# A change to a kernel

A Trainium2 kernel in raw Bass. Each change is traced through the code before it is run; then its result is given, and at the end why.

## The inputs

The reference program's inputs, by name, type and shape:

~~~text
L0_attn_hidden_states: float32 [1, 2048, 128]
L0_attn_w_attn: float32 [128, 384]
L0_attn_b_attn: float32 [384]
L0_attn_w_proj: float32 [128, 128]
L0_attn_b_proj: float32 [128]
L0_ffn_w_gate: float32 [352, 128]
L0_ffn_w_up: float32 [352, 128]
L0_ffn_w_down: float32 [128, 352]
~~~

## The kernel

This version passes the check below. Parts that the changes do not touch are left out, as marked.

~~~python
from contextlib import ExitStack
import concourse.bass as bass
from concourse import mybir
F32 = mybir.dt.float32
BF16 = mybir.dt.bfloat16
I32 = mybir.dt.int32
ALU = mybir.AluOpType
ACT = mybir.ActivationFunctionType
AX_X = mybir.AxisListType.X
P = 128
S, D = 2048, 128
NT = S // P
NH = 16
HD = D // NH
SCALE = float(HD) ** -0.5
GQ = 512
NG = S // GQ
# ... lines 18 to 30 stand in the diff
FFN_BANK = 3
WORK = 3
WORK_BANK = 4
OUT_BANK = 7
# ... lines 35 to 51 stand in the diff
POOL_NS, POOL_START = 1.95, 330
SILU_VEC, SILU_POOL = 3900, 3300
SLACK = 4000
def plan():
# ... lines 56 to 58 left out
    for u, (g, hq) in enumerate(units):
        for a in range(TPG):
            for j in range(4):
                for c in range(g, NG):
                    work = TPG - a if c == g else TPG
# ... lines 64 to 68 left out
    order, pair_vec = [], []
# ... lines 70 to 81 left out
        for (x0, y0), (x1, y1) in zip(corners, corners[1:]):
# ... lines 83 to 85 left out
    def some_maxes(goal):
        nonlocal i, ahead, vec_time, rows_at
        while i < len(maxes) and (ahead < goal or maxes[i][1] == 0):
            item, work = maxes[i]
            i += 1
            if item[0] == "parts":
                stages[0:0] = [("parts", item[1], k) for k in range(PARTS_STAGES)]
                continue
            if rows_at is not None and i >= rows_at[0]:
                order.append(rows_at[1])
                rows_at = None
            order.append(item)
            ahead += work
            vec_time += VEC_START + VEC_NS * P * work
            flush(False)
# ... lines 101 to 138 left out
    for n, w in enumerate(head_work):
        while len(at) < NT and passed >= FFN_AT + FFN_GAP * len(at):
            at.append(n)
# ... lines 142 to 158 stand in the diff
            done += head_work[n]
            order.append(("st", n))
# ... lines 161 to 193 left out
def build(nc, x, w_attn, b_attn, w_proj, b_proj, w_gate, w_up, w_down, out):
    units, steps, order, pair_vec = plan()
    max_items = [o for o in order if o[0] == "max"]
    max_no = {o: n for n, o in enumerate(max_items)}
# ... lines 198 to 210 left out
    def parts_of(u):
        g, hq = units[u]
        return g, hq, len(range(g, NG))
    with ExitStack() as ctx:
        def sb(name, shape, dt):
            return ctx.enter_context(nc.sbuf_tensor(name, shape, dt))
        def sem(name):
            return ctx.enter_context(nc.semaphore(name))
        psum = ctx.enter_context(nc.psum_tensor("psum", [P, 8, 512], F32))
        xin = sb("xin", [P, NT, D], F32)
# ... lines 221 to 228 stand in the diff
        dist = sb("dist", [P, S], F32)
        invd = sb("invd", [P, S // P + 1], F32)
        vaug = sb("vaug", [P, NT, VC * NH + 32 - VC], F32)
        xnT = sb("xnT", [P, S], F32)
# ... lines 233 to 238 left out
        wa = sb("wa", [P, 3 * D], F32)
# ... lines 240 to 242 left out
        wdT = sb("wdT", [P, 3, D], F32)
        bqk = sb("bqk", [P, 2], F32)
        brow = sb("brow", [1, 2 * D], F32)
# ... lines 246 to 251 stand in the diff
        amax = sb("amax", [P, NB], F32)
# ... lines 253 to 278 stand in the diff
        xn_ready = sem("xn_ready")
        xnT_psum = sem("xnT_psum")
        xnT_ready = sem("xnT_ready")
        qkv_psum = sem("qkv_psum")
        qk_f32 = sem("qk_f32")
        part1_ready = sem("part1_ready")
        rest1_ready = sem("rest1_ready")
# ... lines 286 to 301 stand in the diff
        wT_ready = sem("wT_ready")
        gu_psum = sem("gu_psum")
# ... lines 304 to 320 left out
        mT_ready = sem("mT_ready")
        mrow_loaded = [sem(f"mrow_loaded{i}") for i in range(2)]
# ... lines 323 to 336 left out
        def work_bank(n):
            return WORK_BANK + n % WORK
        def qkv_bank(ci):
            return 4 if ci == 0 else 0
        def score_bank(e):
            return e % SB
# ... lines 343 to 346 left out
        gate_psum = psum[:, FFN_BANK, 0:F]
        famax = psum[:, FFN_BANK, F:F + F // BLK]
# ... lines 349 to 380 stand in the diff
                sp.dma_start(xw[:, o:o + 2 * P].rearrange("p (t k) -> p t k", t=2),
                             w[0:2 * P, :].rearrange("(t p) k -> p t k", p=P)).then_inc(w_loaded, 16)
# ... lines 383 to 431 stand in the diff
                    sp.wait_ge(down_used, TPG * (o[1] + 1))
                    sp.dma_start(out_t[:, TPG * g:TPG * (g + 1), :],
                                 xin[:, TPG * g:TPG * (g + 1), :]).then_inc(stored, 16)
            sp.wait_ge(stored, 16 * NG)
# ... lines 436 to 493 stand in the diff
                if o[0] == "minor":
                    u = o[1]
# ... lines 496 to 503 left out
                if o[0] == "quant":
# ... lines 505 to 511 left out
                    g_.tensor_tensor(v.rearrange("p (a b) -> p a b", b=BLK), v.rearrange("p (a b) -> p a b", b=BLK),
                                     fsc[:].rearrange("p (a o) -> p a o", o=1).to_broadcast([P, F // BLK, BLK]),
                                     ALU.mult).then_inc(hq_ready, 1)
# ... lines 515 to 542 stand in the diff
                        ins = a_.activation(
                            vaug[:, TPG * c + a, 0:VC * NH].rearrange("p (h e) -> p h e", e=VC)[:, :, 0:HD],
# ... lines 545 to 550 stand in the diff
                    bank = work_bank(work_no[o])
                    if m < 2:
                        a_.activation((wgT, wuT)[m][:], psum[:, bank, 0:F], ACT.Identity).then_inc(wT_ready, 1)
# ... lines 554 to 557 left out
                if o[0] == "xqT":
                    c = o[1]
                    act.wait_ge(xqT_psum, c + 1)
                    a_.activation(xqT[:, GQ * c:GQ * (c + 1)], psum[:, work_bank(work_no[o]), :],
                                  ACT.Identity).then_inc(xqT_ready, 1)
# ... lines 563 to 569 stand in the diff
                    a_.activation(fbuf[:, 1], psum[:, work_bank(work_no[o]), 0:F], ACT.Identity).then_inc(up_copied, 1)
                if o[0] == "curve":
# ... lines 572 to 588 left out
                if o[0] == "st":
                    e = o[1]
                    p = e // 2
                    _, _, _, n = head(e)
# ... lines 593 to 598 stand in the diff
                    a_.activation(bank if pair_vec[p] else slot(p)[:, e % 2, 0:n], bank,
                                  ACT.Exp, scale=SCALE).then_inc(exp_done, 1)
                if o[0] == "rows":
                    u = o[1]
                    act.wait_ge(mT_psum, u + 1)
                    if u >= 2:
                        act.wait_ge(mrow_loaded[u % 2], 16 * PARTS * (u // 2))
# ... lines 606 to 611 stand in the diff
                    if g >= 1:
                        act.wait_ge(proj_psum, g)
                    a_.activation(attT, psum[:, work_bank(work_no[o]), :], ACT.Identity).then_inc(attT_ready, 1)
# ... lines 615 to 621 left out
        def _(vec):
            v_ = nc.vector
            count = [0]
            def seq(ins):
                count[0] += 1
                ins.then_inc(vec_seq, 1)
                vec.wait_ge(vec_seq, count[0])
# ... lines 629 to 682 stand in the diff
                    up, v, h = (fbuf[:, m] for m in range(1, 4))
                    c = up
                    fb = F // BLK
                    hb = h.rearrange("p (a b) -> p a b", b=BLK)
                    if k == 0:
                        vec.wait_ge(curve_ready, 2 * i + 2)
                        vec.wait_ge(up_copied, i + 1)
                        ins = v_.scalar_tensor_tensor(out=gate_psum, in0=v, scalar=1.0, in1=gate_psum,
# ... lines 691 to 693 left out
                    if k == 1:
                        ins = v_.scalar_tensor_tensor(out=gate_psum, in0=gate_psum, scalar=0.5, in1=h,
                                                      op0=ALU.mult, op1=ALU.mult)
                    if k == 2:
                        ins = v_.tensor_tensor(h, gate_psum, up, ALU.mult)
# ... lines 699 to 704 left out
                    if k == 6:
                        ins = v_.scalar_tensor_tensor(out=v.rearrange("p (a b) -> p a b", b=BLK), in0=hb,
# ... lines 707 to 721 left out
                if o[0] == "max":
                    _, u, a, j, c = o
# ... lines 724 to 729 left out
                if o[0] == "parts":
                    _, u, k = o
# ... lines 732 to 739 left out
                    else:
                        if u >= 2:
                            vec.wait_ge(mT_psum, u - 1)
                        v_.tensor_reduce(mpart[:, s, :, 0], mxp[:, s, :, 0:nc_].rearrange("p (a j) c -> p a j c", j=4),
                                         AX_X, ALU.max, negate=True).then_inc(mneg_ready, 1)
                if o[0] == "weigh" and pair_vec[o[1] // 2]:
                    e = o[1]
# ... lines 747 to 753 stand in the diff
                    v_.tensor_tensor(slot(p)[:, e % 2, 0:n], psum[:, score_bank(e), 0:n], weights(d, n),
                                     ALU.mult).then_inc(weighed_vec, 1)
                if o[0] == "norm":
                    u = o[1]
                    g, hq, _ = parts_of(u)
# ... lines 759 to 769 left out
                if o[0] == "add":
# ... lines 771 to 775 left out
                    projected = psum[:, work_bank(work_no[("project", o[1])]), :].rearrange("p (t d) -> p t d", d=D)
                    v_.tensor_tensor(res, projected, res,
                                     ALU.add).then_inc(fin_ready, 1)
# ... lines 779 to 792 stand in the diff
                kind, which = work_items[n - WORK][0:2]
                if kind == "max":
# ... lines 795 to 807 left out
                else:
                    pe.wait_ge(fin_ready, which + 1)
# ... lines 810 to 819 stand in the diff
                        mm(psum[:, bank + t, :], wa[:, D * t:D * (t + 1)], xnT[:, GQ * c:GQ * (c + 1)],
                           start=True, stop=True).then_inc(qkv_psum, 1)
# ... lines 822 to 829 left out
                if o[0] in ("wT", "xqT"):
                    i = o[1]
# ... lines 832 to 851 stand in the diff
                    t = TILES[i]
                    if i == 0:
# ... lines 854 to 868 left out
                if o[0] == "down":
# ... lines 870 to 873 left out
                    mm(down_out, ones[:], brow[:, D:2 * D], start=False, stop=True).then_inc(down_psum, 1)
                if o[0] == "max":
# ... lines 876 to 887 stand in the diff
                        pe.wait_ge(qk_f32, 2)
# ... lines 889 to 896 stand in the diff
                if o[0] == "rows":
# ... lines 898 to 901 left out
                    rows = psum[0:4 * PARTS, work_bank(w), 0:GQ // 2].bitcast(BF16)
# ... lines 903 to 906 left out
                if o[0] == "st":
                    e = o[1]
                    u, b, d, n = head(e)
                    g, hq, _ = parts_of(u)
# ... lines 911 to 915 left out
                    if b == NT - 1 and e % 4 == 0:
                        pe.wait_ge(mrow_loaded[u % 2], 16 * PARTS * (u // 2 + 1))
                    if e >= SB and pair_vec[(e - SB) // 2]:
# ... lines 919 to 926 stand in the diff
                    ins.then_inc(st_psum, 1)
                if o[0] == "pv":
                    _, u, b = o
                    g, hq, _ = parts_of(u)
# ... lines 931 to 941 left out
                if o[0] == "close":
                    u = o[1]
                    bank = work_bank(work_no[o])
# ... lines 945 to 950 left out
                if o[0] == "turn":
                    g = o[1]
                    bank = work_bank(work_no[o])
# ... lines 954 to 958 left out
                if o[0] == "project":
                    g = o[1]
                    bank = work_bank(work_no[o])
# ... lines 962 to 970 left out
def kernel(**inputs):
# ... lines 972 to 977 left out
    for name in _INS:
        a = _np.ascontiguousarray(inputs[name])
        arrays[f"in_{name}_dram"] = a
        args.append(nc.dram_tensor(f"in_{name}_dram", a.shape, _mybir.dt.from_np(a.dtype), kind="ExternalInput").ap())
# ... lines 982 to 988 left out
~~~

## The check

Each version is built for the chip and then run in the instruction-level simulator with its race detector on. The run must end, and the outputs must be finite and agree with the reference within bounds. A version can fail by a data race, a semaphore race, a deadlock, NaN or inf, wrong values, a read of memory that it has not written, or a refusal by the build. The simulator fills memory that was never written with NaN and refuses most reads of bytes that still belong to an earlier tile. The race detector takes semaphore waits and drains, with what follows from them, as order. Queue order serves between TensorE's matmuls and transposes, except in the row-tile case below; on another engine it does not order a compute instruction's write after an earlier compute instruction's read, whatever the distance. It also counts as data races, when nothing orders them, two engines on one PSUM bank and 32-partition quadrant, reads included; two matmuls from different row tiles of one tiling mode into one bank and quadrant; and two Pool instructions in which different Q7 cores both read or both write the same 16 partitions, the cores being counted from each operand's start partition. A wait on an engine's compute instruction covers its earlier compute instructions. Most reads of SBUF or PSUM bytes last written under another tensor's name are refused, padding included.

## Change 1, to the kernel above

~~~diff
--- before.py
+++ after.py
@@ -18,13 +18,14 @@
 TPG = GQ // P
 NQ = NH // 4
 PARTS = 3
-ROWS_PAD = 96
-MROW = ROWS_PAD
+MROW = PARTS * PARTS * HD
 F = 352
 BLK = 16
 FCH = [(0, 128), (128, 128), (256, 96)]
 XW = S + 6 * P + F
 NB = XW // BLK
+WHALF = (XW - S) // 2
+PIECES = [(S, WHALF), (S + WHALF, WHALF)] + [(S - GQ * (k + 1), GQ) for k in range(NG)]
 VC = HD + 1
 SLOTS = 8
 SB = 3
@@ -35,17 +36,16 @@
 LAG = 12
 NEG = -1e30
 EPS = 1e-5
-LIST = P * (S // P + 1)
 BELOW_TIE = 1.0 - 3 * 2.0 ** -23
 EXPONENT = 0x7F800000
 ROUND = 1.5 * 2.0 ** 22
 CHUNKS = [3, 2, 1, 0]
 GROUPS = [3, 1, 0, 2]
 TILES = [TPG * g + a for g in GROUPS for a in range(TPG)]
-FIRST_LEAD = 40 + 3 * 16
+UNIT0 = 40
+FIRST_LEAD = UNIT0 + 3 * 16
 SOON, SOON_MORE = 32, 24
 ROWS_LATER = 8
-BEFORE_TURNS = 18
 FFN_AT, FFN_GAP = 30, 125
 PARTS_STAGES, SILU_STAGES = 2, 9
 VEC_NS, VEC_START = 1.05, 70
@@ -142,17 +142,32 @@
         passed += w
     for tile, n in enumerate(at):
         late += [(n, ("gu", tile)), (n, ("curve", tile)), (n + 2, ("silu", tile))]
-    for ci in range(NG):
-        order.append(("qkv", ci))
-        for k in range(4):
-            if ci >= 2:
-                some_maxes(ahead + 1)
-            order.append(("split", 2 * ci + k // 2, k % 2))
-        if ci < 2:
-            order += [("fp4", k) for k in ((0, 1, 2), (3, 4))[ci]]
-    some_maxes(BEFORE_TURNS * TPG)
+    def project_chunk(ci):
+        order.extend([("xnT", ci), ("qkv", ci)])
+    def split_chunk(ci):
+        order.extend(("split", 2 * ci + t, k) for k in range(2) for t in range(2))
+    def take_maxes(work):
+        some_maxes(ahead + work)
+    order += [("ln", 0), ("inv",)]
+    project_chunk(0)
+    order.append(("ln", 1))
+    split_chunk(0)
+    project_chunk(1)
+    order.append(("ln", 2))
+    order.append(("dist",))
+    split_chunk(1)
+    project_chunk(2)
+    order.append(("ln", 3))
+    split_chunk(2)
+    project_chunk(3)
+    take_maxes(UNIT0)
+    split_chunk(3)
+    order.extend([("fp4", 0), ("fp4", 1)])
+    take_maxes(UNIT0 / 2)
+    order.extend([("fp4", 2), ("fp4", 3)])
+    some_maxes(FIRST_LEAD)
+    order.extend([("fp4", 4), ("fp4", 5)])
     order += [("wT", m) for m in range(3)] + [("xqT", c) for c in range(NG)]
-    some_maxes(FIRST_LEAD)
     for n in range(len(head_work) + LAG + 28):
         now = n
         if n < len(head_work):
@@ -221,8 +236,6 @@
         xw = sb("xw", [P, XW], F32)
         ring = sb("ring", [P, SLOTS, 2, GQ], F32)
         ring_flat = ring[:].rearrange("p a b c -> p (a b c)")
-        qv = ring_flat[:, 0:XW]
-        qc = ring_flat[:, XW:2 * XW]
         kop = sb("kop", [P, NH, S], BF16)
         qop = sb("qop", [P, 2, NH, GQ], BF16)
         fbuf = xw[:, 0:4 * F].rearrange("p (k f) -> p k f", k=4)
@@ -246,6 +259,7 @@
         ones = sb("ones", [1, P], F32)
         identf = sb("identf", [P, P], F32)
         identb = sb("identb", [P, P], BF16)
+        flip = sb("flip", [P, P], F32)
         tri_q = sb("tri_q", [P, P], BF16)
         tri_k = sb("tri_k", [P, P], BF16)
         st1 = sb("st1", [P, 6, NT], F32)
@@ -253,26 +267,33 @@
         sc = sb("sc", [P, NB], F32)
         fsc = sb("fsc", [P, F // BLK], F32)
         qf = osb
-        ones3 = ring_flat[0:PARTS, 2 * SLOTS * GQ - GQ:2 * SLOTS * GQ]
-        qr = ring_flat[:, 2 * XW:2 * XW + 2 * GQ].rearrange("p (t n) -> p t n", t=2)
-        qpart = sb("qpart", [P, 2, PARTS, GQ], BF16)
+        qc = [sb(f"qc{i}", [P, WHALF], F32) for i in range(2)]
+        ones3 = qc[1][0:PARTS, 0:GQ]
+        sq = ring_flat[:, 0:GQ].rearrange("p (t d) -> p t d", d=D)
+        hankel = ring_flat[:, GQ:GQ + S]
+        qr = ring_flat[:, GQ + S:3 * GQ + S].rearrange("p (t n) -> p t n", t=2)
+        qpart = [sb("qpart", [P, 2, PARTS, GQ], BF16)[:],
+                 ring_flat[:, 2 * SLOTS * GQ - PARTS * GQ:2 * SLOTS * GQ].bitcast(BF16).rearrange(
+                     "p (t i n) -> p t i n", t=2, i=PARTS)]
         mxp = sb("mxp", [P, 2, TPG * 4, NG], F32)
         mneg = sb("mneg", [P, 2, TPG, 4], F32)
         mres = sb("mres", [P, 2, TPG, 4], F32)
         mpart = sb("mpart", [P, 2, TPG, PARTS, 4], BF16)
         mrow = sb("mrow", [4 * PARTS, 2, GQ], BF16)
         inv_dram = nc.dram_tensor("inv_dram", [P * (S // P + 1)], F32, kind="Internal").ap()
-        rows_dram = nc.dram_tensor("rows_dram", [P * LIST], F32, kind="Internal").ap()
-        parts_dram = nc.dram_tensor("parts_dram", [2, PARTS, P, S], BF16, kind="Internal").ap()
-        x_loaded = sem("x_loaded")
+        parts_dram = nc.dram_tensor("parts_dram", [2, NG, PARTS, HD, NH, GQ], BF16, kind="Internal").ap()
+        x_loaded = [sem(f"x_loaded{c}") for c in range(NG)]
+        wa_loaded = sem("wa_loaded")
         w_loaded = sem("w_loaded")
         zeroed = sem("zeroed")
+        hankel_loaded = sem("hankel_loaded")
+        dist_psum = sem("dist_psum")
+        dist_ready = sem("dist_ready")
         pool_seq = sem("pool_seq")
         consts_ready = sem("consts_ready")
         iota_ready = sem("iota_ready")
         inv_ready = sem("inv_ready")
         inv_stored = sem("inv_stored")
-        dist_loaded = sem("dist_loaded")
         vec_seq = sem("vec_seq")
         var_ready = sem("var_ready")
         std_ready = sem("std_ready")
@@ -286,16 +307,16 @@
         part2_ready = sem("part2_ready")
         part3_ready = sem("part3_ready")
         v_ready = sem("v_ready")
-        parts_stored = [sem(f"parts_stored{i}") for i in range(2)]
+        parts_stored = [sem(f"parts_stored{n}") for n in range(2 * NG)]
         ones_source = sem("ones_source")
-        k_zeroed = sem("k_zeroed")
-        q_zeroed = sem("q_zeroed")
         vones_ready = sem("vones_ready")
         kop_loaded = [sem(f"kop_loaded{c}") for c in range(NG)]
         qop_loaded = [sem(f"qop_loaded{c}") for c in range(NG)]
+        quad_loaded = sem("quad_loaded")
         ones_rows = sem("ones_rows")
         round_ready = sem("round_ready")
         xwq_ready = sem("xwq_ready")
+        fp4_seq = sem("fp4_seq")
         xqT_psum = sem("xqT_psum")
         xqT_ready = sem("xqT_ready")
         wT_psum = sem("wT_psum")
@@ -349,32 +370,29 @@
         down_out = psum[:, FFN_BANK, 0:D]
         x_t = x[0].rearrange("(t p) d -> p t d", p=P)
         out_t = out[0].rearrange("(t p) d -> p t d", p=P)
-        N_W = 10
-        def load_qop(sp, gi):
-            g = GROUPS[gi]
-            cols = slice(GQ * g, GQ * (g + 1))
-            if gi < 2:
-                sp.wait_ge(q_zeroed, gi + 1)
-            sp.wait_ge(parts_stored[0], 16 * (CHUNKS.index(g) + 1))
+        N_W = 6
+        def part(n, i):
+            return qpart[n // 2 % 2][:, n % 2, i]
+        def load_k(sp, c, h0, h1, signal):
             for i in range(PARTS):
-                for j in range(PARTS):
-                    r = HD * (PARTS * i + j)
-                    sp.dma_start(qop[r:r + HD, gi % 2, :, :],
-                                 parts_dram[0, i, :, cols].rearrange("(h d) n -> d h n", d=HD)
-                                 ).then_inc(qop_loaded[g], 16)
+                r = PARTS * HD * i
+                sp.dma_start(kop[r:r + PARTS * HD, h0:h1, GQ * c:GQ * (c + 1)],
+                             parts_dram[1, c, :, :, h0:h1].rearrange("j d h n -> (j d) h n")).then_inc(signal, 16)
+        def load_q(sp, gi, h0, h1, signal):
+            for i in range(PARTS):
+                r = PARTS * HD * i
+                part_i = parts_dram[0, GROUPS[gi], i:i + 1, :, h0:h1].rearrange("i d h n -> i d (h n)")
+                sp.dma_start(qop[r:r + PARTS * HD, gi % 2, h0:h1, :].rearrange("p h n -> p (h n)"),
+                             part_i.to_broadcast([PARTS, HD, (h1 - h0) * GQ])).then_inc(signal, 16)
         def slot(p):
             return ring[:, p % SLOTS]
         def weights(d, n):
             return dist[:, S - P - P * d:S - P - P * d + n]
         @block.sync
         def _(sp):
-            for c in range(NG):
-                sp.dma_start(xin[:, TPG * c:TPG * (c + 1), :], x_t[:, TPG * c:TPG * (c + 1), :]).then_inc(x_loaded, 16)
-            sp.dma_start(wa[:], w_attn).then_inc(w_loaded, 16)
-            sp.dma_start(bqk[:], b_attn[0:2 * D].rearrange("(t p) -> p t", p=P),
-                         allow_slow_non_contiguous=True).then_inc(w_loaded, 16)
-            sp.dma_start(brow[:, 0:D], b_attn[2 * D:3 * D].rearrange("(a n) -> a n", a=1)).then_inc(w_loaded, 16)
-            sp.dma_start(brow[:, D:2 * D], b_proj.rearrange("(a n) -> a n", a=1)).then_inc(w_loaded, 16)
+            for c in CHUNKS:
+                sp.dma_start(xin[:, TPG * c:TPG * (c + 1), :], x_t[:, TPG * c:TPG * (c + 1), :]
+                             ).then_inc(x_loaded[c], 16)
             sp.wait_ge(zeroed, 1)
             for m, w in enumerate((w_gate, w_up)):
                 o = S + 3 * P * m
@@ -383,49 +401,42 @@
                 sp.dma_start(xw[0:F - 2 * P, o + 2 * P:o + 3 * P], w[2 * P:F, :]).then_inc(w_loaded, 16)
             sp.dma_start(xw[:, S + 6 * P:XW], w_down).then_inc(w_loaded, 16)
             sp.dma_start(wp[:], w_proj).then_inc(w_loaded, 16)
-            sp.wait_ge(inv_ready, 1)
-            sp.dma_start(inv_dram.rearrange("(p n) -> p n", p=P), invd[:]).then_inc(inv_stored, 16)
-            sp.wait_ge(inv_stored, 16)
-            sp.dma_start(rows_dram.rearrange("(c y) -> c y", c=P),
-                         bass.AP(inv_dram.tensor, 0, [[0, P], [1, LIST]])).then_inc(inv_stored, 16)
-            sp.wait_ge(inv_stored, 32)
-            sp.dma_start(dist[:], bass.AP(rows_dram.tensor, P - 1, [[LIST - 1, P], [1, S]])).then_inc(dist_loaded, 16)
-            for ci, c in enumerate(CHUNKS):
-                cols = slice(GQ * c, GQ * (c + 1))
-                for t in range(2):
-                    n = 2 * ci + t
-                    sp.wait_ge(part3_ready, n + 1)
-                    sp.dma_start(parts_dram[t, :, :, cols].rearrange("i p n -> p i n"),
-                                 qpart[:, t]).then_inc(parts_stored[t], 16)
-                sp.wait_ge(parts_stored[1], 16 * (ci + 1))
-                sp.wait_ge(k_zeroed, ci + 1)
-                for i in range(PARTS):
-                    for j in range(PARTS):
-                        r = HD * (PARTS * i + j)
-                        sp.dma_start(kop[r:r + HD, :, cols],
-                                     parts_dram[1, j, :, cols].rearrange("(h d) n -> d h n", d=HD)
-                                     ).then_inc(kop_loaded[c], 16)
-                if c in GROUPS[:2]:
-                    load_qop(sp, GROUPS.index(c))
             sp.wait_ge(ones_source, 1)
-            sp.wait_ge(k_zeroed, NG)
             sp.dma_start(kop[MROW:MROW + PARTS].rearrange("p h (s n) -> p (h s) n", n=2 * GQ),
                          ones3.bitcast(BF16).rearrange("p (o n) -> p o n", o=1).to_broadcast(
                              [PARTS, NH * S // (2 * GQ), 2 * GQ])).then_inc(ones_rows, 16)
+            sp.wait_ge(inv_ready, 1)
+            sp.dma_start(inv_dram.rearrange("(p n) -> p n", p=P), invd[:]).then_inc(inv_stored, 16)
+            for ci, c in enumerate(CHUNKS):
+                for i, ready in enumerate((part1_ready, part2_ready, part3_ready)):
+                    for t in range(2):
+                        n = 2 * ci + t
+                        sp.wait_ge(ready, n + 1)
+                        sp.dma_start(parts_dram[t, c, i].rearrange("d h n -> h d n"), part(n, i)).then_inc(parts_stored[n], 16)
+                if ci == 0:
+                    sp.wait_ge(parts_stored[0], 16 * PARTS)
+                    load_q(sp, 0, 0, 4, quad_loaded)
+                    sp.wait_ge(parts_stored[1], 16 * PARTS)
+                    load_k(sp, c, 0, 4, quad_loaded)
+                    sp.wait_ge(inv_stored, 16)
+                    sp.dma_start(hankel, bass.AP(inv_dram.tensor, 0, [[1, P], [1, S]])).then_inc(hankel_loaded, 16)
+                    load_q(sp, 0, 4, NH, qop_loaded[c])
+                    load_k(sp, c, 4, NH, kop_loaded[c])
+                    continue
+                sp.wait_ge(parts_stored[2 * ci + 1], 16 * PARTS)
+                load_k(sp, c, 0, NH, kop_loaded[c])
+                if c == GROUPS[1]:
+                    sp.wait_ge(parts_stored[2 * ci], 16 * PARTS)
+                    load_q(sp, 1, 0, NH, qop_loaded[c])
             for o in order:
-                if o[0] == "rows":
-                    u = o[1]
-                    g, hq, _ = parts_of(u)
-                    sp.wait_ge(mT_ready, u + 1)
-                    for i in range(PARTS):
-                        sp.dma_start(qop[MROW + i:MROW + i + 1, u // NQ % 2, 4 * hq:4 * hq + 4, :],
-                                     mrow[4 * i:4 * i + 4, u % 2, :]).then_inc(mrow_loaded[u % 2], 16)
                 if o[0] == "st":
                     u, _, d, _ = head(o[1])
                     gi = u // NQ
                     if o[1] % 4 == 3 and d == 0 and units[u][1] == NQ - 1 and gi + 2 < NG:
                         sp.wait_ge(st_psum, o[1] + 1)
-                        load_qop(sp, gi + 2)
+                        g = GROUPS[gi + 2]
+                        sp.wait_ge(parts_stored[2 * CHUNKS.index(g)], 16 * PARTS)
+                        load_q(sp, gi + 2, 0, NH, qop_loaded[g])
                 if o[0] == "store":
                     g = GROUPS[o[1]]
                     sp.wait_ge(fin_ready, o[1] + 1)
@@ -436,58 +447,49 @@
         @block.gpsimd
         def _(pool):
             g_ = nc.gpsimd
-            g_.memset(xw[:, S:S + 6 * P], 0.0).then_inc(zeroed, 1)
-            g_.memset(ones[:], 1.0).then_inc(pool_seq, 1)
+            g_.iota(invd[:].bitcast(I32), pattern=[[-1, S // P + 1]], base=S,
+                    channel_multiplier=-(S // P + 1)).then_inc(iota_ready, 1)
             g_.memset(identf[:], 0.0).then_inc(pool_seq, 1)
             g_.memset(identb[:], 0.0).then_inc(pool_seq, 1)
-            g_.memset(tri_q[:], 0.0).then_inc(pool_seq, 1)
-            g_.memset(tri_k[:], 0.0).then_inc(pool_seq, 1)
-            g_.memset(mxp[:].rearrange("p a b c -> p (a b c)"), NEG).then_inc(pool_seq, 1)
-            pool.wait_ge(pool_seq, 6)
+            pool.wait_ge(pool_seq, 2)
             for m in (identf, identb):
                 g_.affine_select(out=m[:], in_=m[:], compare_op=ALU.not_equal, fill=1.0, base=0,
                                  pattern=[[-1, P]], channel_multiplier=1).then_inc(consts_ready, 1)
+            g_.memset(ones[:], 1.0).then_inc(consts_ready, 1)
+            g_.memset(xw[:, S:S + 6 * P], 0.0).then_inc(zeroed, 1)
+            g_.memset(ones3, 1.0019378662109375).then_inc(ones_source, 1)
+            g_.memset(tri_q[:], 0.0).then_inc(pool_seq, 1)
+            g_.memset(tri_k[:], 0.0).then_inc(pool_seq, 1)
+            g_.memset(flip[:], 0.0).then_inc(pool_seq, 1)
+            g_.memset(mxp[:].rearrange("p a b c -> p (a b c)"), NEG).then_inc(pool_seq, 1)
+            pool.wait_ge(pool_seq, 6)
+            g_.affine_select(out=flip[:], in_=flip[:], compare_op=ALU.not_equal, fill=1.0, base=1 - P,
+                             pattern=[[1, P]], channel_multiplier=1).then_inc(consts_ready, 1)
             g_.affine_select(out=tri_q[:], in_=tri_q[:], compare_op=ALU.is_ge, fill=NEG, base=0,
                              pattern=[[1, P]], channel_multiplier=-1).then_inc(consts_ready, 1)
             g_.affine_select(out=tri_k[:], in_=tri_k[:], compare_op=ALU.is_ge, fill=NEG, base=0,
                              pattern=[[-1, P]], channel_multiplier=1).then_inc(consts_ready, 1)
-            g_.iota(invd[:].bitcast(I32), pattern=[[-1, S // P + 1]], base=S,
-                    channel_multiplier=-(S // P + 1)).then_inc(iota_ready, 1)
-            pool.wait_ge(iota_ready, 1)
-            pool.wait_ge(consts_ready, 4)
-            def zero_k(ci):
-                c = CHUNKS[ci]
-                g_.memset(kop[64:P, :, GQ * c:GQ * (c + 1)].bitcast(F32), 0.0).then_inc(k_zeroed, 1)
-                pool.wait_ge(k_zeroed, ci + 1)
-            def zero_q(slot_):
-                g_.memset(qop[64:P, slot_].rearrange("p a b -> p (a b)").bitcast(F32), 0.0).then_inc(q_zeroed, 1)
-                pool.wait_ge(q_zeroed, slot_ + 1)
-            zero_k(0)
-            zero_q(0)
             heads = vaug[:, :, 0:VC * NH].rearrange("p t (h e) -> p t h e", e=VC)
             g_.memset(heads[:, :, :, HD:VC], 1.0).then_inc(vones_ready, 1)
             g_.memset(vaug[:, :, VC * NH:], 1.0).then_inc(vones_ready, 1)
-            g_.memset(ones3, 1.0019378662109375).then_inc(ones_source, 1)
-            pool.wait_ge(vones_ready, 2)
-            pool.wait_ge(ones_source, 1)
-            zero_k(1)
-            zero_q(1)
-            zero_k(2)
-            zero_k(3)
-            pool.wait_ge(round_ready, 1)
-            g_.tensor_tensor(qv, qv, qc, ALU.add).then_inc(pool_seq, 1)
-            pool.wait_ge(pool_seq, 7)
-            g_.tensor_tensor(qv, qv, qc, ALU.subtract).then_inc(pool_seq, 1)
-            pool.wait_ge(pool_seq, 8)
-            g_.tensor_tensor(qv.rearrange("p (a b) -> p a b", b=BLK), qv.rearrange("p (a b) -> p a b", b=BLK),
-                             sc[:].rearrange("p (a o) -> p a o", o=1).to_broadcast([P, NB, BLK]),
-                             ALU.mult).then_inc(xwq_ready, 1)
             for o in order:
+                if o[0] == "fp4":
+                    n = o[1]
+                    x0, w = PIECES[n]
+                    v, c = xw[:, x0:x0 + w], qc[n % 2][:, 0:w]
+                    pool.wait_ge(round_ready, n + 1)
+                    g_.tensor_tensor(v, v, c, ALU.add).then_inc(fp4_seq, 1)
+                    pool.wait_ge(fp4_seq, 2 * n + 1)
+                    g_.tensor_tensor(v, v, c, ALU.subtract).then_inc(fp4_seq, 1)
+                    pool.wait_ge(fp4_seq, 2 * n + 2)
+                    blocks = v.rearrange("p (a b) -> p a b", b=BLK)
+                    g_.tensor_tensor(blocks, blocks, sc[:, x0 // BLK:(x0 + w) // BLK].rearrange(
+                        "p (a o) -> p a o", o=1).to_broadcast([P, w // BLK, BLK]), ALU.mult).then_inc(xwq_ready, 1)
                 if o[0] == "weigh" and o[1] % 2 == 1 and not pair_vec[o[1] // 2]:
                     p = o[1] // 2
                     _, _, d, n = head(o[1])
                     if weighed(p, False) == 0:
-                        pool.wait_ge(dist_loaded, 16)
+                        pool.wait_ge(dist_ready, NG)
                     pool.wait_ge(exp_done, 2 * p + 2)
                     both = weights(d, n).rearrange("p (o n) -> p o n", o=1).to_broadcast([P, 2, n])
                     g_.tensor_tensor(slot(p)[:, :, 0:n], slot(p)[:, :, 0:n], both, ALU.mult).then_inc(weighed_pool, 1)
@@ -515,28 +517,41 @@
         @block.scalar
         def _(act):
             a_ = nc.scalar
-            act.wait_ge(var_ready, 1)
-            a_.activation(st1[:, 3], st1[:, 2], ACT.Sqrt).then_inc(std_ready, 1)
-            for ci, c in enumerate(CHUNKS):
-                act.wait_ge(xnT_psum, ci + 1)
-                a_.activation(xnT[:, GQ * c:GQ * (c + 1)], psum[:, c, :], ACT.Identity).then_inc(xnT_ready, 1)
-            act.wait_ge(w_loaded, 16 * N_W)
+            act.dma_start(wa[:], w_attn).then_inc(wa_loaded, 16)
+            act.dma_start(bqk[:], b_attn[0:2 * D].rearrange("(t p) -> p t", p=P),
+                          allow_slow_non_contiguous=True).then_inc(wa_loaded, 16)
+            act.dma_start(brow[:, 0:D], b_attn[2 * D:3 * D].rearrange("(a n) -> a n", a=1)).then_inc(wa_loaded, 16)
+            act.dma_start(brow[:, D:2 * D], b_proj.rearrange("(a n) -> a n", a=1)).then_inc(wa_loaded, 16)
+            def deviation(ci):
+                act.wait_ge(var_ready, ci + 1)
+                tiles = slice(TPG * CHUNKS[ci], TPG * CHUNKS[ci] + TPG)
+                a_.activation(st1[:, 3, tiles], st1[:, 2, tiles], ACT.Sqrt).then_inc(std_ready, 1)
+            deviation(0)
+            act.wait_ge(wa_loaded, 16 * 4)
             for o in order:
+                if o[0] == "xnT":
+                    ci, c = o[1], CHUNKS[o[1]]
+                    act.wait_ge(xnT_psum, ci + 1)
+                    a_.activation(xnT[:, GQ * c:GQ * (c + 1)], psum[:, FFN_BANK, :], ACT.Identity).then_inc(xnT_ready, 1)
                 if o[0] == "qkv":
                     ci, c = o[1], CHUNKS[o[1]]
                     for t in range(2):
                         n = 2 * ci + t
                         act.wait_ge(qkv_psum, 3 * ci + t + 1)
+                        if ci >= 2:
+                            act.wait_ge(parts_stored[n - 4], 16 * PARTS)
+                        a_.activation(part(n, 0), psum[:, qkv_bank(ci) + t, :], ACT.Identity,
+                                      bias=bqk[:, t:t + 1]).then_inc(part1_ready, 1)
                         if ci >= 1:
-                            act.wait_ge(part3_ready, n - 1)
+                            act.wait_ge(rest1_ready, n - 1)
                         a_.activation(qf[:, t], psum[:, qkv_bank(ci) + t, :], ACT.Identity,
                                       bias=bqk[:, t:t + 1]).then_inc(qk_f32, 1)
-                        act.wait_ge(qk_f32, n + 1)
-                        if ci >= 1:
-                            act.wait_ge(parts_stored[t], 16 * ci)
-                        a_.activation(qpart[:, t, 0], qf[:, t], ACT.Identity).then_inc(part1_ready, 1)
+                        if t == 0 and ci + 1 < NG:
+                            deviation(ci + 1)
+                    for t in range(2):
+                        n = 2 * ci + t
                         act.wait_ge(rest1_ready, n + 1)
-                        a_.activation(qpart[:, t, 1], qr[:, t], ACT.Identity).then_inc(part2_ready, 1)
+                        a_.activation(part(n, 1), qr[:, t], ACT.Identity).then_inc(part2_ready, 1)
                     act.wait_ge(qkv_psum, 3 * ci + 3)
                     act.wait_ge(vones_ready, 2)
                     for a in range(TPG):
@@ -545,6 +560,11 @@
                             psum[:, qkv_bank(ci) + 2, P * a:P * (a + 1)].rearrange("p (h d) -> p h d", d=HD),
                             ACT.Identity)
                     ins.then_inc(v_ready, 1)
+                if o[0] == "dist":
+                    for k in range(NG):
+                        act.wait_ge(dist_psum, k + 1)
+                        a_.activation(dist[:, GQ * k:GQ * (k + 1)], psum[:, OUT_BANK, :], ACT.Identity
+                                      ).then_inc(dist_ready, 1)
                 if o[0] == "wT":
                     m = o[1]
                     act.wait_ge(wT_psum, m + 1)
@@ -563,7 +583,7 @@
                 if o[0] == "gu":
                     i = o[1]
                     if i == 0:
-                        act.wait_ge(xwq_ready, 1)
+                        act.wait_ge(xwq_ready, len(PIECES))
                     else:
                         act.wait_ge(hT_psum, i)
                     act.wait_ge(gu_psum, i + 1)
@@ -593,6 +613,9 @@
                     bank = psum[:, score_bank(e), 0:n]
                     if e == 0:
                         act.wait_ge(part3_ready, 2 * NG)
+                    if e == 12:
+                        for store in parts_stored:
+                            act.wait_ge(store, 16 * PARTS)
                     act.wait_ge(st_psum, e + 1)
                     if not pair_vec[p] and p >= SLOTS:
                         act.wait_ge(pv_done, (p - SLOTS) // 2 + 1)
@@ -606,6 +629,11 @@
                     w = work_no[o]
                     a_.activation(mrow[:, u % 2, :], psum[0:4 * PARTS, work_bank(w), 0:GQ // 2].bitcast(BF16),
                                   ACT.Identity).then_inc(mT_ready, 1)
+                    hq = parts_of(u)[1]
+                    act.wait_ge(mT_ready, u + 1)
+                    for i in range(PARTS):
+                        act.dma_start(qop[MROW + i:MROW + i + 1, u // NQ % 2, 4 * hq:4 * hq + 4, :],
+                                      mrow[4 * i:4 * i + 4, u % 2, :]).then_inc(mrow_loaded[u % 2], 16)
                 if o[0] == "turn":
                     g = o[1]
                     act.wait_ge(attT_psum, g + 1)
@@ -629,54 +657,67 @@
             def spread(ap, n, k):
                 return ap.rearrange("p (a o) -> p a o", o=1).to_broadcast([P, n, k])
             xn = xw[:, 0:S].rearrange("p (t d) -> p t d", d=D)
-            sq = ring_flat[:, S:2 * S].rearrange("p (t d) -> p t d", d=D)
-            vec.wait_ge(x_loaded, 16 * NG)
-            seq(v_.tensor_reduce(st1[:, 0], xin[:], AX_X, ALU.add))
-            seq(v_.tensor_scalar(st1[:, 1], st1[:, 0], 1.0 / D, None, ALU.mult))
-            seq(v_.tensor_tensor(xn, xin[:], spread(st1[:, 1], NT, D), ALU.subtract))
-            seq(v_.tensor_tensor(sq, xn, xn, ALU.mult))
-            seq(v_.tensor_reduce(st1[:, 0], sq, AX_X, ALU.add))
-            v_.tensor_scalar(st1[:, 2], st1[:, 0], 1.0 / D, EPS, ALU.mult, ALU.add).then_inc(var_ready, 1)
-            vec.wait_ge(std_ready, 1)
-            seq(v_.reciprocal(st1[:, 4], st1[:, 3]))
-            seq(v_.tensor_tensor(st1[:, 4], st1[:, 4], st1[:, 2], ALU.mult))
-            seq(v_.tensor_tensor(st1[:, 5], st1[:, 4], st1[:, 3], ALU.add))
-            seq(v_.tensor_scalar(st1[:, 4], st1[:, 5], 0.5, None, ALU.mult))
-            seq(v_.reciprocal(st1[:, 5], st1[:, 4]))
-            v_.tensor_tensor(xn, xn, spread(st1[:, 5], NT, D), ALU.mult).then_inc(xn_ready, 1)
-            vec.wait_ge(iota_ready, 1)
-            seq(v_.tensor_copy(invd[:], invd[:].bitcast(I32)))
-            seq(v_.tensor_scalar(invd[:], invd[:], 1.0, None, ALU.max))
-            v_.reciprocal(invd[:], invd[:]).then_inc(inv_ready, 1)
-            def fp4_stage(n):
+            def layernorm(ci):
+                t0 = TPG * CHUNKS[ci]
+                tiles = slice(t0, t0 + TPG)
+                x_c, xn_c, sq_c = xin[:, tiles], xn[:, tiles], sq
+                vec.wait_ge(x_loaded[CHUNKS[ci]], 16)
+                seq(v_.tensor_reduce(st1[:, 0, tiles], x_c, AX_X, ALU.add))
+                seq(v_.tensor_scalar(st1[:, 1, tiles], st1[:, 0, tiles], 1.0 / D, None, ALU.mult))
+                seq(v_.tensor_tensor(xn_c, x_c, spread(st1[:, 1, tiles], TPG, D), ALU.subtract))
+                seq(v_.tensor_tensor(sq_c, xn_c, xn_c, ALU.mult))
+                seq(v_.tensor_reduce(st1[:, 0, tiles], sq_c, AX_X, ALU.add))
+                v_.tensor_scalar(st1[:, 2, tiles], st1[:, 0, tiles], 1.0 / D, EPS, ALU.mult,
+                                 ALU.add).then_inc(var_ready, 1)
+                vec.wait_ge(std_ready, ci + 1)
+                seq(v_.reciprocal(st1[:, 4, tiles], st1[:, 3, tiles]))
+                seq(v_.tensor_tensor(st1[:, 4, tiles], st1[:, 4, tiles], st1[:, 2, tiles], ALU.mult))
+                seq(v_.tensor_tensor(st1[:, 5, tiles], st1[:, 4, tiles], st1[:, 3, tiles], ALU.add))
+                seq(v_.tensor_scalar(st1[:, 4, tiles], st1[:, 5, tiles], 0.5, None, ALU.mult))
+                seq(v_.reciprocal(st1[:, 5, tiles], st1[:, 4, tiles]))
+                v_.tensor_tensor(xn_c, xn_c, spread(st1[:, 5, tiles], TPG, D), ALU.mult).then_inc(xn_ready, 1)
+            def inverse_list():
+                vec.wait_ge(iota_ready, 1)
+                seq(v_.tensor_copy(invd[:], invd[:].bitcast(I32)))
+                seq(v_.tensor_scalar(invd[:], invd[:], 1.0, None, ALU.max))
+                v_.reciprocal(invd[:], invd[:]).then_inc(inv_ready, 1)
+            def fp4_scale(n):
+                x0, w = PIECES[n]
+                v, c, of = xw[:, x0:x0 + w], qc[n % 2][:, 0:w], slice(x0 // BLK, (x0 + w) // BLK)
+                blocks = v.rearrange("p (a b) -> p a b", b=BLK)
                 if n == 0:
                     vec.wait_ge(w_loaded, 16 * N_W)
-                    vec.wait_ge(xn_ready, 1)
-                    seq(v_.tensor_reduce(amax[:], blocks, AX_X, ALU.max, apply_absolute_value=True))
-                    seq(v_.tensor_scalar(sc[:], amax[:], 1.0 / 6.0, 1e-12, ALU.mult, ALU.max))
                 if n == 1:
-                    seq(v_.reciprocal(amax[:], sc[:]))
-                if n == 2:
-                    seq(v_.scalar_tensor_tensor(out=qv.rearrange("p (a b) -> p a b", b=BLK), in0=blocks,
-                                                scalar=BELOW_TIE, in1=spread(amax[:], NB, BLK),
-                                                op0=ALU.mult, op1=ALU.mult))
-                if n == 3:
-                    seq(v_.tensor_scalar(qc.bitcast(I32), qv.bitcast(I32), EXPONENT, None, ALU.bitwise_and))
-                if n == 4:
-                    v_.tensor_scalar(qc, qc, 1.0, ROUND, ALU.max, ALU.mult).then_inc(round_ready, 1)
-            blocks = xw[:].rearrange("p (a b) -> p a b", b=BLK)
+                    vec.wait_ge(ones_rows, 16)
+                if n >= 2:
+                    vec.wait_ge(fp4_seq, 2 * n - 2)
+                    vec.wait_ge(xnT_psum, n - 1)
+                seq(v_.tensor_reduce(amax[:, of], blocks, AX_X, ALU.max, apply_absolute_value=True))
+                seq(v_.tensor_scalar(sc[:, of], amax[:, of], 1.0 / 6.0, 1e-12, ALU.mult, ALU.max))
+                seq(v_.reciprocal(amax[:, of], sc[:, of]))
+                seq(v_.scalar_tensor_tensor(out=blocks, in0=blocks, scalar=BELOW_TIE,
+                                            in1=spread(amax[:, of], w // BLK, BLK), op0=ALU.mult, op1=ALU.mult))
+                seq(v_.tensor_scalar(c.bitcast(I32), v.bitcast(I32), EXPONENT, None, ALU.bitwise_and))
+                v_.tensor_scalar(c, c, 1.0, ROUND, ALU.max, ALU.mult).then_inc(round_ready, 1)
             for o in order:
+                if o[0] == "ln":
+                    layernorm(o[1])
+                if o[0] == "inv":
+                    inverse_list()
                 if o[0] == "fp4":
-                    fp4_stage(o[1])
+                    fp4_scale(o[1])
                 if o[0] == "split":
                     _, n, k = o
                     t = n % 2
                     if k == 0:
                         vec.wait_ge(part1_ready, n + 1)
-                        v_.tensor_tensor(qr[:, t], qf[:, t], qpart[:, t, 0], ALU.subtract).then_inc(rest1_ready, 1)
+                        vec.wait_ge(qk_f32, n + 1)
+                        if n >= 2:
+                            vec.wait_ge(part3_ready, n - 1)
+                        v_.tensor_tensor(qr[:, t], qf[:, t], part(n, 0), ALU.subtract).then_inc(rest1_ready, 1)
                     else:
                         vec.wait_ge(part2_ready, n + 1)
-                        v_.tensor_tensor(qpart[:, t, 2], qr[:, t], qpart[:, t, 1],
+                        v_.tensor_tensor(part(n, 2), qr[:, t], part(n, 1),
                                          ALU.subtract).then_inc(part3_ready, 1)
                 if o[0] == "silu":
                     _, i, k = o
@@ -747,7 +788,7 @@
                     p = e // 2
                     _, _, d, n = head(e)
                     if weighed(p, True) == 0 and e % 2 == 0:
-                        vec.wait_ge(dist_loaded, 16)
+                        vec.wait_ge(dist_ready, NG)
                     vec.wait_ge(exp_done, e + 1)
                     if p >= SLOTS:
                         vec.wait_ge(pv_done, (p - SLOTS) // 2 + 1)
@@ -779,14 +820,7 @@
         @block.tensor
         def _(pe):
             mm = nc.tensor.matmul
-            pe.wait_ge(consts_ready, 4)
-            pe.wait_ge(xn_ready, 1)
-            for c in CHUNKS:
-                for t in range(TPG * c, TPG * (c + 1)):
-                    ins = nc.tensor.transpose(psum[:, c, P * (t % TPG):P * (t % TPG + 1)],
-                                              xw[:, P * t:P * (t + 1)], identf[:])
-                ins.then_inc(xnT_psum, 1)
-            pe.wait_ge(w_loaded, 16 * N_W)
+            pe.wait_ge(consts_ready, 3)
             def work_free(n):
                 if n < WORK:
                     return
@@ -810,10 +844,29 @@
             seen_k = [False] * NG
             seen_q = [False] * NG
             for o in order:
+                if o[0] == "xnT":
+                    ci, c = o[1], CHUNKS[o[1]]
+                    pe.wait_ge(xn_ready, ci + 1)
+                    if ci >= 1:
+                        pe.wait_ge(xnT_ready, ci)
+                    for t in range(TPG * c, TPG * (c + 1)):
+                        ins = nc.tensor.transpose(psum[:, FFN_BANK, P * (t % TPG):P * (t % TPG + 1)],
+                                                  xw[:, P * t:P * (t + 1)], identf[:])
+                    ins.then_inc(xnT_psum, 1)
+                if o[0] == "dist":
+                    pe.wait_ge(hankel_loaded, 16)
+                    pe.wait_ge(consts_ready, 6)
+                    for k in range(NG):
+                        if k >= 1:
+                            pe.wait_ge(dist_ready, k)
+                        mm(psum[:, OUT_BANK, :], flip[:], hankel[:, GQ * k:GQ * (k + 1)],
+                           start=True, stop=True).then_inc(dist_psum, 1)
                 if o[0] == "qkv":
                     ci, c = o[1], CHUNKS[o[1]]
                     bank = qkv_bank(ci)
-                    pe.wait_ge(xnT_ready, ci + 1 if ci == 0 else NG)
+                    if ci == 0:
+                        pe.wait_ge(wa_loaded, 16 * 4)
+                    pe.wait_ge(xnT_ready, ci + 1)
                     for t in range(2):
                         if ci >= 2:
                             pe.wait_ge(qk_f32, 2 * (ci - 1) + t + 1)
@@ -832,20 +885,20 @@
                     bank = work_bank(work_no[o])
                     work_free(work_no[o])
                 if o[0] == "wT":
-                    pe.wait_ge(xwq_ready, 1)
+                    pe.wait_ge(xwq_ready, len(PIECES))
                     for m, (f0, k) in enumerate(FCH):
                         if i < 2:
                             c0 = S + 3 * P * i + P * m
-                            ins = nc.tensor.transpose(psum[:, bank, f0:f0 + k], qv[0:k, c0:c0 + P], identf[0:k, 0:k])
+                            ins = nc.tensor.transpose(psum[:, bank, f0:f0 + k], xw[0:k, c0:c0 + P], identf[0:k, 0:k])
                         else:
                             c0 = S + 6 * P + f0
-                            ins = nc.tensor.transpose(psum[0:k, bank, P * m:P * (m + 1)], qv[:, c0:c0 + k], identf[:])
+                            ins = nc.tensor.transpose(psum[0:k, bank, P * m:P * (m + 1)], xw[:, c0:c0 + k], identf[:])
                     ins.then_inc(wT_psum, 1)
                 if o[0] == "xqT":
-                    pe.wait_ge(xwq_ready, 1)
+                    pe.wait_ge(xwq_ready, len(PIECES))
                     for t in range(TPG * i, TPG * (i + 1)):
                         ins = nc.tensor.transpose(psum[:, bank, P * (t % TPG):P * (t % TPG + 1)],
-                                                  qv[:, P * t:P * (t + 1)], identf[:])
+                                                  xw[:, P * t:P * (t + 1)], identf[:])
                     ins.then_inc(xqT_psum, 1)
                 if o[0] == "gu":
                     i = o[1]
@@ -876,12 +929,16 @@
                     _, u, a, j, c = o
                     g, hq, _ = parts_of(u)
                     h = 4 * hq + j
-                    if not seen_q[g]:
+                    m = max_no[o]
+                    if m == 0:
+                        pe.wait_ge(quad_loaded, 16 * 6)
+                        pe.wait_ge(consts_ready, 6)
+                    if u >= 1 and not seen_q[g]:
                         seen_q[g] = True
-                        pe.wait_ge(qop_loaded[g], 16 * 9)
-                    if not seen_k[c]:
+                        pe.wait_ge(qop_loaded[g], 16 * 3)
+                    if u >= 1 and not seen_k[c]:
                         seen_k[c] = True
-                        pe.wait_ge(kop_loaded[c], 16 * 9)
+                        pe.wait_ge(kop_loaded[c], 16 * 3)
                     w = work_no[o]
                     work_free(w)
                     if w == 0:
@@ -889,8 +946,8 @@
                         pe.wait_ge(v_ready, 1)
                     k0 = P * (TPG * g + a) if c == g else GQ * c
                     n = GQ * (c + 1) - k0
-                    ins = mm(psum[:, work_bank(w), 0:n], qop[0:ROWS_PAD, u // NQ % 2, h, P * a:P * (a + 1)],
-                             kop[0:ROWS_PAD, h, k0:k0 + n], start=True, stop=(c != g))
+                    ins = mm(psum[:, work_bank(w), 0:n], qop[0:MROW, u // NQ % 2, h, P * a:P * (a + 1)],
+                             kop[0:MROW, h, k0:k0 + n], start=True, stop=(c != g))
                     if c == g:
                         ins = mm(psum[:, work_bank(w), 0:P], identb[:], tri_q[:], start=False, stop=True)
                     ins.then_inc(scores_psum, 1)
@@ -919,8 +976,8 @@
                         pe.wait_ge(weighed_vec, heads_weighed(e - SB + 1))
                     elif e >= SB:
                         pe.wait_ge(exp_done, e - SB + 1)
-                    ins = mm(psum[:, score_bank(e), 0:n], kop[:, h, P * b:P * (b + 1)],
-                             qop[:, u // NQ % 2, h, 0:n], start=True, stop=(d >= TPG))
+                    ins = mm(psum[:, score_bank(e), 0:n], kop[0:MROW + PARTS, h, P * b:P * (b + 1)],
+                             qop[0:MROW + PARTS, u // NQ % 2, h, 0:n], start=True, stop=(d >= TPG))
                     if d < TPG:
                         ins = mm(psum[:, score_bank(e), P * d:P * (d + 1)], identb[:], tri_k[:],
                                  start=False, stop=True)
~~~

### Trace

1. The hunks, in the diff's order:
 - Constants: MROW goes 96 to 72; WHALF=560; PIECES added; LIST and ROWS_PAD go.
 - Plan: the prologue becomes ordered items (ln, inv, xnT, dist, qkv, split, fp4, maxes).
 - Buffers: `flip` and two `qc` are new; `hankel`, `sq`, `qr` and a second qpart sit in `ring`; parts_dram is reshaped; qv is gone.
 - Semaphores: per-chunk x_loaded, wa_loaded, quad_loaded, per-n parts_stored, fp4_seq, dist_psum/dist_ready.
 - SP: new loads and stores; the mrow loads move to ScalarE's queue.
 - Pool: constants reordered, kop/qop zeroing dropped, fp4 in pieces.
 - ScalarE and VectorE: layernorm and split per chunk.
 - PE: transposes in bank 3, dist in bank 7, operands cut to 72 and 75 rows.

2. Rows of kop/qop without zeroing. `load_k` writes rows 24i..24i+23 for i=0..2, so 0..71; `load_q` the same. The ones DMA writes kop 72..74, the mrow DMAs qop 72..74. The max matmul reads `0:MROW`, the st matmul `0:MROW + PARTS`=75. Is row 75 or above read? No printed reader does. Row 24i+8j+d pairs q part i with k part j, all nine products.

3. Load shapes. Destination [24, 2048] against source [3, 8, 2048]: equal element counts, partitions in dim 0 of the SBUF side. The mrow DMA also pairs [1,4,512] with [4,512]. The store pairs [16,8,512] in DRAM with [128,512] in SBUF, p = 8h+d, which matches head layout. The Trainium skill's DMA page warns about SBUF patterns stepping partitions in later dims; here none is written that way.

4. dist. `inv_dram[i]` = 1/max(2048-i,1). hankel[p,y]=inv[p+y], largest index 127+2047=2174 < 2176. flip is 1 where p+m=127. The product is inv[127-m+y]; the old read at P-1+p(LIST-1)+y gives list index 127-p+y. Equal. PE waits hankel_loaded 16 and consts_ready 6 (identf, identb, ones, flip, tri_q, tri_k). Bank 7: `pe.wait_ge(dist_ready, k)` for k=1..3; the last ScalarE read precedes any weighing by `dist_ready, NG`, hence any later pv fed by it.

5. Ring aliasing, in fp32 columns: sq 0..511, hankel 512..2559, qr 2560..3583, qpart[1] 6656..8191. Slots are 1024 wide. Can exp at e=0 overwrite hankel still being read? ScalarE waited dist_psum 4 earlier. qr (slots 2, 3): e=0 waits `part3_ready, 2 * NG`, which follows every part2 read. qpart[1] touches slots 6 and 7, first used by p=6, e=12, where all eight `parts_stored` are awaited at 48. VectorE and Pool writes there follow exp_done of e=12 or later. Closed, all under the name ring.

6. qpart reuse. For n=4, ScalarE waits parts_stored[0] ≥ 48 before writing part(4,0); part(4,1) follows on the same engine, part(4,2) waits part2_ready 5. qf for n=2 waits rest1_ready 1. qr for n=2: part3_ready 1, and that split waited part2_ready 1.

7. fp4 pieces: (2048,560), (2608,560), (1536,512), (1024,512), (512,512), (0,512); 560/16=35 blocks, 198 in all. In place over xn: piece n≥2 is CHUNKS[n-2], and `xnT_psum, n - 1` covers its transposes. qc reuse: fp4_seq ≥ 2n-2 is the subtract of piece n-2. ones3 lies in qc[1], columns 0..511; n=1 waits ones_rows 16. sc slices are disjoint and covered by round_ready.

8. fbuf lies in xw columns 0..1407, which xqT now reads from xw. Can the first fbuf write overtake the transposes? ScalarE copied xqT after xqT_psum 4 before any gu, so they are finished. VectorE follows curve_ready.

9. Dropped waits. PE no longer waits w_loaded directly; wp and the weights arrive through w_loaded 96 (4+1+1=6 DMAs) on VectorE, round_ready, xwq_ready 6. brow, bqk and wa: wa_loaded 64, four DMAs. mxp memset: pool_seq 6 precedes the last consts, which PE waits for at m=0.

10. Deadlock. VectorE ln1 needs std_ready 2, issued by `deviation(1)` inside qkv0 after t=0, with no need of ln1's result. ln2 follows split 0; deviation(2) in qkv1 waits var_ready 3, and split 0 needs only part2 of qkv0. Last: ln3 follows split 1, deviation(3) lies in qkv2. dist stalls PE until hankel, which needs part3 of n=0,1 only. The 40 maxes stand before split 3 on VectorE: unit 0 has 4·(4+3+2+1)=40 work, all chunk 3 and heads 0..3, fed by quad_loaded 96 (6 DMAs); PE qkv3 needs qk_f32 5, 6 from qkv2. No cycle.

11. mrow DMAs on ScalarE: `act.wait_ge(mT_ready, u + 1)` precedes them. Overwriting qop rows 72..74 of group gi while st of gi-2 reads? The maxes of gi waited qop_loaded, issued after st_psum of that last st; PE order carries it to mT_psum. Closed.

12. PSUM. xnT in bank 3 alternates through xnT_ready ci. qkv0 uses 4..6, the rest 0..2; the first max (w==0) waits qk_f32 2 and v_ready 1. The V bank wait lies in unprinted lines.

13. Space. New SBUF is flip 512 B plus 2·2240 B, 4992 B per partition. The visible large tensors (kop 64 KiB, qop and ring 32 each, xw 12.4, vaug 10.4, four of 6 to 8) leave a narrow margin, but several allocations (osb among them) are unprinted, so no total can be formed. Also unprinted: whether the quant lines count pool_seq, which now stops at 6 rather than 8.

14. Weighing: each printed access has an ordering line. The riskiest is qpart[1] inside slots 6 and 7, closed by the e == 12 waits. What remains is unprinted space and counts. The forecast is a pass.

Verdict before the run: it passes the check (chance of passing: 75 in 100).

### Result

The version passed the check. It also gave the right result on a Trainium2 chip.

## Why change 1 passed

A near version deadlocked:

~~~text
DeadlockException: Deadlock detected!
simulate(): machine quiescent with 25 timeline(s) still parked — deadlock:
  core 0 I-116: parked on SemWait { wait: SyncWait { sync_type: semaphore, id: 125, ant_name: Some("part2_ready"), wait_mode: sem_ge_imm, wait_value: Some(5), wait_reg: None }, receive_overhead_ns: 0 }
  core 0 I-202: parked on SemWait { wait: SyncWait { sync_type: semaphore, id: 148, ant_name: Some("round_ready"), wait_mode: sem_ge_imm, wait_value: Some(1), wait_reg: None }, receive_overhead_ns: 35 }
[cut]
~~~

From that version to this one:

~~~diff
--- before.py
+++ after.py
@@ -159,10 +159,9 @@
     project_chunk(2)
     order.append(("ln", 3))
+    split_chunk(2)
     project_chunk(3)
-    take_maxes(UNIT0 / 2)
-    split_chunk(2)
-    take_maxes(UNIT0 / 2)
+    take_maxes(UNIT0)
+    split_chunk(3)
     order.extend([("fp4", 0), ("fp4", 1)])
-    split_chunk(3)
     take_maxes(UNIT0 / 2)
     order.extend([("fp4", 2), ("fp4", 3)])
~~~

The riskiest place is VectorE's prologue order: `take_maxes(UNIT0)` puts unit 0's score maxes ahead of `split_chunk(3)`. PE must reach those maxes after `("qkv", 3)`, which waits `pe.wait_ge(xnT_ready, ci + 1)`, value 4. ScalarE makes that fourth increment in `("xnT", 3)`, behind all of its `("qkv", 2)`, where it waits `act.wait_ge(rest1_ready, n + 1)`, values 5 and 6. VectorE supplies those in split 2. `split_chunk(2)` before `project_chunk(3)` and `take_maxes(UNIT0)` keeps split 2 ahead of every max, so no cycle forms. ScalarE may stall in `("qkv", 3)` for split 3; no unit 0 max needs that work.

The near version put `take_maxes(UNIT0 / 2)` before `split_chunk(2)`. VectorE waited for scores, PE for `xnT_ready` 4, ScalarE for `rest1_ready` 5, and that increment stood behind the maxes. The message fits: with no `rest1_ready` 5 there is no `part2_ready` 5, on which I-116 is parked (likely SP's store), and VectorE never reaches the first fp4 piece, so Pool's I-202 is parked on `round_ready` 1. The three parked engines of the cycle itself fall in the cut part, and VectorE's max waits are not printed. The rule is from the code: each engine runs `order` in sequence.

The trace in hindsight. The forecast was right. Step 10 decided it: it placed unit 0's maxes before split 3 and took PE's `("qkv", 3)` back to ScalarE's `("qkv", 2)`. It named only `qk_f32` 5 and 6, though; the link that closes a cycle if split 2 moves behind the maxes, `xnT_ready` 4, was not traced there. One count in step 10 is wrong: "the 40 maxes" are 16 max items, four `a` times four `j` on chunk 3, whose work adds up to 40; the order it argues from is not affected. Step 12 left the V bank wait to unprinted lines, and step 13 left the space total and the later `pool_seq` counts to them. The pass settles that the kernel fits and that the check finds no fault in those waits.

To carry over. When work is reordered in a list that several engines walk in sequence, trace the consumer moved earlier back through every semaphore its producers wait on, including the producer's own earlier items, and confirm that no such increment now stands behind the moved item.
